# A change to a kernel

A Trainium2 kernel in Tile. Each change is traced through the code before it is run; then its result is given, and at the end why.

## The inputs

From the reference program:

~~~python
kernel_name = 'mk_conv_attn_hybrid_d2_conv_nchw128_340f67'
~~~

The reference program's inputs, by name, type and shape:

~~~text
x: float32 [8, 128, 64, 64]
L0_conv_W_in: float32 [128, 512]
L0_conv_conv_w: float32 [256, 2]
L0_conv_conv_b: float32 [256]
L0_conv_W_x: float32 [256, 40]
L0_conv_W_dt: float32 [8, 256]
L0_conv_b_dt: float32 [256]
L0_conv_A_log: float32 [256, 16]
L0_conv_D: float32 [256]
L0_conv_W_out: float32 [256, 128]
L0_conv_gn_gamma: float32 [128]
L0_conv_gn_beta: float32 [128]
L1_attn_W1: float32 [256, 16]
L1_attn_b1: float32 [16]
L1_attn_w2: float32 [16, 1]
L1_attn_b2: float32 [1]
L1_ffn_gate_w: float32 [64, 128]
L1_ffn_gate_b: float32 [64]
L1_ffn_weight1: float32 [64, 129, 512]
L1_ffn_weight2: float32 [64, 513, 128]
~~~

## The kernel

This version passes the check below. Parts that the changes do not touch are left out, as marked.

~~~python
from contextlib import ExitStack
import concourse.bass as bass
import concourse.tile as tile
from concourse import mybir
from concourse.bass import ds, ts
from concourse.masks import make_identity
from concourse._compat import with_exitstack
F32 = mybir.dt.float32
AF = mybir.ActivationFunctionType
ALU = mybir.AluOpType
AX = mybir.AxisListType
P = 128
CH = 512
NS = 16
# ... lines 15 to 52 left out
):
    nc = tc.nc
    B = x.shape[0]
    L = x.shape[2] * x.shape[3]
    NCH = L // CH
# ... lines 58 to 106 left out
    for at, lo, hi in ((0, DTR, DTR + NS), (32, DTR + NS, DTR + 2 * NS), (64, 0, DTR), (96, 0, DTR)):
        nc.sync.dma_start(wx[:, :, at : at + hi - lo], W_x[:, lo:hi].rearrange("(h p) m -> p h m", p=P))
# ... lines 109 to 131 left out
    with (
        tc.tile_pool(name="prep", bufs=1) as prep,
        tc.tile_pool(name="prep_psum", bufs=1, space=bass.MemoryType.PSUM) as pp,
    ):
# ... lines 136 to 166 left out
        for base, (lo, hi) in zip((0, 64, 96), GROUPS):
            for k in range(hi - lo):
                bits = spread[:, lo + k, base : base + (1 << (hi - lo))].rearrange("p (h t l) -> p h t l", t=2, l=1 << k)
# ... lines 170 to 202 left out
    def mamba(mw, small, psum):
# ... lines 204 to 324 left out
        def sums(c, h):
# ... lines 326 to 340 left out
        def store(c):
# ... lines 342 to 347 left out
            ch[c] = {key: v for key, v in ch[c].items() if key[0] == "hs"} | {"o": o}
# ... lines 349 to 433 left out
        for p in range(NC + NCH + 7):
# ... lines 435 to 438 left out
            def on(c, step, *args):
                if c is not None:
# ... lines 441 to 463 left out
            on(c4, sums, 0)
            on(c3, scan, 2)
            on(c3, outputs, 2)
            on(c4, sums, 1)
            on(c3, others)
            on(c3, vanish)
            on(c2, rounded)
            on(c8, tokens)
            on(c4, gated)
            on(c7, turn)
            on(c1, silu_x)
            on(c1, gate)
            if p < NC + 3:
                on(c5, normal)
            elif p == NC + 3:
                for c in range(NC - NCH, NC):
                    normal(c)
            on(c1, silu_z)
            if p <= NC + 3:
                nc.scalar.preload_act_table_set(LOG_EXP)
            on(c7, taken)
            on(c8, turn_back)
            on(c9, vectors)
            on(c4, back)
            on(c2, inputs)
            on(c4, store)
    def attend(aw, small, ap):
        tiles = []
        for b in range(B):
            for ic in range(NCH):
                d = NQ * ic
                row = [[(jb, 0, CH, 0)] for jb in range(d + 1)]
                row.insert(0 if ic % 2 else d + 1, [(d + 2, 2 * P, 2 * P, 2 * P)])
                row.append([(d + 1, P, 3 * P, P), (d + 3, 3 * P, P, 0)])
                tiles += [(b, ic, pieces) for pieces in row]
        per = len(tiles) // B
        U, V, tok, tt, lnf = {}, {}, {}, {}, {}
        den, num, av, mix, sums, m = {}, {}, {}, {}, {}, {}
        def off(i):
            return min(at for _, _, _, at in tiles[i][2])
        def rounds(cur, nxt):
            parts = [(i, which) for i, which in ((nxt, 0), (cur, 1)) if i is not None]
            for i, which in parts:
                s = "DN"[which]
                (den, num)[which][i] = (
                    ap.tile([P, 2, CH], F32, tag=f"{s}12", name=f"{s}12_{i}"),
                    ap.tile([P, CH], F32, tag=f"{s}0", name=f"{s}0_{i}"),
                )
            for g, ab, rows, k in ((1, 1, 0, 32), (2, 1, 64, 32), (0, 0, 0, 64)):
                for i, which in parts:
                    b, ic, pieces = tiles[i]
                    r = slice(rows + k * which, rows + k * (which + 1))
                    t12, t0 = (den, num)[which][i]
                    for jb, q, n, at in pieces:
                        nc.tensor.matmul(
                            t12[:, g - 1, at : at + n] if g else t0[:, at : at + n],
                            lhsT=V[b, jb // NQ][r, ab, ts(jb % NQ, P)],
                            rhs=U[b, ic][r, ab, q : q + n],
                            start=True,
                            stop=True,
                        )
        def room(k):
            mix[k] = aw.tile([P, 4, CH], F32, tag="mix", bufs=4, name=f"mix{k + 2}")
        def inverses(k, nxt, last):
            x = mix[k]
            if nxt is not None:
                lo = off(nxt)
                d12, d0 = den.pop(nxt)
                nc.scalar.activation(x[:, 1:3, lo:], d12[:, :, lo:], AF.Ln)
                nc.scalar.activation(x[:, 0, lo:], d0[:, lo:], AF.Ln)
            if nxt is not None and last is not None and off(nxt) == off(last):
                nc.scalar.activation(x[:, :, lo:], x[:, :, lo:], AF.Exp, scale=-1.0)
            else:
                if nxt is not None:
                    nc.scalar.activation(x[:, :3, lo:], x[:, :3, lo:], AF.Exp, scale=-1.0)
                if last is not None:
                    lo = off(last)
                    nc.scalar.activation(x[:, 3, lo:], x[:, 3, lo:], AF.Exp, scale=-1.0)
        def ratios(k):
            lo = off(k)
# ... lines 544 to 550 stand in the diff
                if jb >= NQ * ic:
                    e = mix[k + 1][:, 3, ds(at, P)]
# ... lines 553 to 560 stand in the diff
            if first:
                av[0] = ap.tile([P, CH], F32, tag="av", name=f"av{k}")
            for jb, q, n, at in pieces:
                nc.tensor.matmul(
                    av[0][:, q : q + n],
                    lhsT=tok[b, jb // NQ][:, jb % NQ, :],
                    rhs=mix[k + 1][:, 3, at : at + n],
# ... lines 568 to 577 stand in the diff
            st = small.tile([P, NQ, 6], F32, tag="st", name=f"st{n}")
            mv = small.tile([P, NQ, 2], F32, tag="lmv", name=f"lmv{n}")
            rs = small.tile([P, NQ], F32, tag="rs", name=f"rs{n}")
            for q in range(NQ):
                nc.vector.bn_stats(st[:, q, :], src[:, q, :])
            yield "v"
            for q in range(NQ):
                nc.vector.bn_aggr(mv[:, q, :], st[:, q, :])
            nc.vector.tensor_scalar(rs, mv[:, :, 1], EPS, None, ALU.add)
            yield "v"
            nc.scalar.activation(rs, rs, AF.Ln)
            nc.scalar.activation(rs, rs, AF.Exp, scale=-0.5)
            yield "v"
            for q in range(NQ):
                nc.vector.tensor_scalar(
                    dst[:, q, :], src[:, q, :], mv[:, q, 0:1], rs[:, q : q + 1], ALU.subtract, ALU.mult
                )
        def transposed(n, src, dst):
            yield "p"
            pb = bank(f"pb{n}")
            for q in range(NQ):
                nc.tensor.transpose(pb[:, ts(q, P)], src[:, q, :], ident)
            yield "v"
            nc.vector.tensor_copy(dst, pb)
        def bring(b, g):
            n = f"{b}_{g}"
            c = b * NCH + g
            u = U[b, g] = aw.tile([P, 2, CH], F32, tag="U", bufs=4, name=f"U{n}")
            v = V[b, g] = aw.tile([P, 2, CH], F32, tag="V", bufs=NCH + 1, name=f"V{n}")
            queues = (nc.scalar, nc.gpsimd) if c == 0 else (nc.sync, nc.sync)
            for ab, to, at, k in ((1, 0, 64, 32), (1, 64, 96, 32), (0, 0, 0, 64)):
                for which in range(2):
                    rows = slice(to + k * which, to + k * (which + 1))
                    queues[0].dma_start(u[rows, ab, :], uv_dram[c][0, at : at + k, :])
                    queues[1].dma_start(v[rows, ab, :], uv_dram[c][1 + which, at : at + k, :])
            t = tt[b, g] = aw.tile([P, NQ, P], F32, tag="tt", bufs=6, name=f"tt{n}")
            k = tok[b, g] = aw.tile([P, NQ, P], F32, tag="tok", bufs=NCH + 1, name=f"tok{n}")
            for r, dst in enumerate((t, k)):
                nc.sync.dma_start(dst.rearrange("p q c -> p (q c)"), k_dram[c][r])
        def finish(b, ic):
            n = f"{b}_{ic}"
            t = tt[b, ic]
            yield "v"
            for half in range(2):
                yield "p"
                pt = bank(f"pav{n}_{half}")[:, : 2 * (P + 1)].rearrange("p (q c) -> p q c", c=P + 1)
                for q in range(2):
                    nc.tensor.matmul(
                        pt[:, q, :], lhsT=sums[b, ic][:, ts(2 * half + q, P)], rhs=back, start=True, stop=True
                    )
                yield "v"
                rd = small.tile([P, 2], F32, tag="rd", name=f"rd{n}_{half}")
                nc.vector.tensor_scalar(rd, pt[:, :, P], tiny, None, ALU.add)
                nc.vector.reciprocal(rd, rd)
                for q in range(2):
                    k = 2 * half + q
                    nc.vector.scalar_tensor_tensor(
                        t[:, k, :], pt[:, q, :P], rd[:, q : q + 1], t[:, k, :], ALU.mult, ALU.add
                    )
            nc.sync.dma_start(t_dram[b][:, ts(ic, CH)], t.rearrange("p q c -> p (q c)"))
            sums.pop((b, ic))
            routing.append(route(b, ic))
            if ic == NCH - 1:
                routing.append(choose(b))
        def route(b, g):
            n = f"{b}_{g}"
            yield "v"
            if g == 0:
                m[b] = (
                    aw.tile([NE, L], F32, tag="m", name=f"m{b}"),
                    small.tile([NE, NCH, TOPK], F32, tag="cand", name=f"cand{b}"),
                )
            f = lnf[b, g] = aw.tile([P, NQ, P], F32, tag="lnf", bufs=NCH + 1, name=f"lnf{n}")
            yield from normalise(f"f{n}", tt.pop((b, g)), f)
            x = aw.tile([P, CH], F32, tag="xT", bufs=2, name=f"xf{n}")
            yield from transposed(f"f{n}", f, x)
            yield "p"
            pl = bank(f"pl{n}")
            nc.tensor.matmul(pl[:NE, :], lhsT=gwT, rhs=x, start=True, stop=True)
            yield "v"
# ... lines 658 to 660 left out
        def choose(b):
# ... lines 662 to 678 left out
            for h in range(NCH // 2):
                part = w[:, ts(h, 2 * CH)]
                nc.scalar.activation(part, part, AF.Exp, bias=mx[:, 0:1], accum_out=z[:, h : h + 1])
                for g in (2 * h, 2 * h + 1):
                    yield "v"
                    part = w[:, ts(g, CH)]
                    rest = aw.tile([NE, CH], F32, tag="rest", bufs=2, name=f"rest{n}_{g}")
# ... lines 686 to 695 left out
            if b == B - 1:
                mts = []
                for g, tag in enumerate(("D0", "N0", "av", "ms")):
# ... lines 699 to 702 left out
                    mT = aw.tile([P, 8, NE], F32, tag="mT", bufs=2, name=f"mT{n}_{g}")
                    (nc.scalar.copy if g % 2 else nc.vector.tensor_copy)(mT, pm)
                    mts.append(mT)
# ... lines 706 to 710 left out
            for g in range(NCH // 2):
# ... lines 712 to 716 left out
                mT = aw.tile([P, 8, NE], F32, tag="mT", bufs=2, name=f"mT{n}_{g}")
# ... lines 718 to 745 left out
        def halves(tag, bufs, name):
            return [aw.tile([P, 2, CH], F32, tag=tag, bufs=bufs, name=f"{name}_{i}") for i in range(2)]
        def fetch(g):
            if g % 6 == 5:
                first = [aw.tile([P, CH], F32, tag="tok", bufs=NCH + 1, name=f"wa{g}_{j}") for j in range(4)]
                second = [aw.tile([P, CH], F32, tag="tok", bufs=NCH + 1, name=f"wb{g}_{j}") for j in range(4)]
# ... lines 752 to 754 left out
            else:
                whole = aw.tile([P, 4, CH], F32, tag="mix", bufs=4, name=f"wa{g}")
# ... lines 757 to 763 left out
        def stand(g):
            pick = aw.tile([NE, 4, 32], F32, tag="pick", bufs=4, name=f"pick{g}")
            one = ident[:NE, :NE].rearrange("e (j g) -> e j g", g=NE // 4)[:, :, g]
            nc.gpsimd.tensor_copy(pick, one.unsqueeze(2).to_broadcast([NE, 4, 32]))
            vecs = aw.tile([P, 4, 4, B], F32, tag="vecs", bufs=2, name=f"vecs{g}")
# ... lines 769 to 773 left out
        def hidden(g):
# ... lines 775 to 784 left out
            hid = hids[g] = aw.tile([P, NH, P], F32, tag="hid", bufs=2, name=f"hid{g}")
            nc.scalar.activation(hid.rearrange("m h p -> m p h"), ph.rearrange("m (p h) -> m p h", h=NH), AF.Gelu)
        def turned(g):
# ... lines 788 to 791 left out
            hids[g] = aw.tile([P, NH, P], F32, tag="hidT", bufs=2, name=f"hidT{g}")
            nc.vector.tensor_copy(hids[g].rearrange("p h m -> p (h m)"), pt)
        def outs(g):
            po = ap.tile([P, CH], F32, tag=("av", "ms")[g % 2], name=f"po_e{g}")[:, :P]
# ... lines 796 to 801 left out
                        lhsT=hid[:, h, ts(j, 32)],
                        rhs=second[j][:, ts(h, P)],
                        start=False,
                        stop=h == NH - 1,
                    )
            if g % 4 == 0:
                outs4[0] = aw.tile([P, 4, P], F32, tag="lnf", bufs=NCH + 1, name=f"oall{g}")
            nc.vector.tensor_copy(outs4[0][:, g % 4, :], po)
            if g % 4 == 3:
                for j in range(4):
                    nc.gpsimd.dma_start(
                        oe_dram[:, NE // 4 * j + g - 3 : NE // 4 * j + g + 1, :], outs4[0][32 * j : 32 * j + B, :, :]
                    )
            if g == NE // 4 - 1:
                oe[0] = aw.tile([P, B, P], F32, tag="oe", name="oe")
                for half in range(2):
                    nc.gpsimd.dma_start(oe[0][64 * half : 64 * half + NE], oe_dram.rearrange("b e o -> e b o"))
        def gather(b):
            t, w = [], []
            for h in range(2):
                t.append(aw.tile([P, 4, CH], F32, tag="mix", bufs=4, name=f"tb{b}_{h}"))
                nc.sync.dma_start(t[h].rearrange("p k c -> p (k c)"), t_dram[b][:, ts(h, L // 2)])
                w.append(aw.tile([P, 2, CH], F32, tag="V", bufs=NCH + 1, name=f"mb{b}_{h}"))
                for half in range(2):
                    nc.sync.dma_start(
                        w[h][64 * half : 64 * half + NE].rearrange("e k c -> e (k c)"),
                        m_dram[b][:, ts(2 * half + h, 2 * CH)],
                    )
            return t, w
        def scatter(b, t, w):
            for u in range(2):
                r = [aw.tile([P, 2, CH], F32, tag="U", bufs=4, name=f"rb{b}_{u}_{half}") for half in range(2)]
                for k in range(2):
                    if k:
                        pf = [ap.tile([P, CH], F32, tag=tag, name=f"pf{b}_{u}_{tag}") for tag in ("D0", "N0")]
                    else:
                        pf = [
                            ap.tile([P, 2, CH], F32, tag=tag, name=f"pf{b}_{u}_{tag}")[:, 0, :]
                            for tag in ("D12", "N12")
                        ]
                    for half in range(2):
                        rows = slice(64 * half, 64 * half + NE)
                        nc.tensor.matmul(
                            pf[half], lhsT=oe[0][rows, b, :], rhs=w[u][rows, k, :], start=True, stop=False
                        )
                    for half in range(2):
                        for q in range(NQ):
                            nc.tensor.matmul(
                                pf[half][:, ts(q, P)],
                                lhsT=t[half][:, 2 * u + k, ts(q, P)],
                                rhs=ident,
                                start=False,
                                stop=q == NQ - 1,
                            )
                    nc.scalar.copy(r[0][:, k, :], pf[0])
                    nc.vector.tensor_copy(r[1][:, k, :], pf[1])
                for half in range(2):
                    nc.gpsimd.dma_start(
                        outf[b, :, ts(2 * half + u, 2 * CH)], r[half].rearrange("p k c -> p (k c)")
                    )
        def verdict():
            yield "v"
            most = small.tile([P, 1], F32, tag="most", name="most")
            nc.vector.tensor_reduce(most, faded.rearrange("p c h -> p (c h)"), AX.X, ALU.add)
            yield "p"
            total = bank("fade_total")
            nc.tensor.matmul(total[:1, :1], lhsT=most, rhs=ones[:, 0:1], start=True, stop=True)
            yield "v"
            flag = small.tile([1, 1], F32, tag="flag", name="fade_flag")
            nc.vector.tensor_scalar(flag, total[:1, :1], 0.0, None, ALU.is_equal)
            nc.vector.tensor_copy(flag_i, flag)
        finishing, routing = [], [verdict()]
        waits = {}
        def upcoming(lane):
            while lane:
                if id(lane[0]) not in waits:
                    waits[id(lane[0])] = next(lane[0], None)
                if waits[id(lane[0])] is not None:
                    return waits[id(lane[0])]
                del waits[id(lane[0])]
# ... lines 882 to 892 stand in the diff
        nc.scalar.preload_act_table_set(LOG_EXP)
        for g in range(3):
            bring(0, g)
        lanes = [finishing, routing]
        n = len(tiles)
        weighed = []
        for i in range(-2, n + 3):
            cur = i if 0 <= i < n else None
            nxt = i + 2 if i + 2 < n else None
            last = i - 1 if 0 <= i - 1 < n else None
            if 0 <= i < n:
                b, at = divmod(i, per)
                for more, g in begin.get(at, []):
                    if b + more < B:
                        bring(b + more, g)
            if i == -2:
# ... lines 909 to 929 stand in the diff
        nc.sync.dma_start(wb2, weight2[:, NH * P, :])
        rounds_ = NE // 4
# ... lines 932 to 939 stand in the diff
            if g < rounds_:
                if g + 1 < rounds_:
                    stand(g + 1)
                hidden(g)
            if 0 <= g - 1 < rounds_:
                turned(g - 1)
            if g >= 2:
                outs(g - 2)
                if g + 4 < rounds_:
                    fetch(g + 4)
        for b in range(2):
            ready[b] = gather(b)
        for b in range(B):
            scatter(b, *ready.pop(b))
            if b + 2 < B:
                ready[b + 2] = gather(b + 2)
    with (
        tc.tile_pool(name="mwork", bufs=1) as mw,
        tc.tile_pool(name="msmall", bufs=2) as small,
        tc.tile_pool(name="mpsum", bufs=1, space=bass.MemoryType.PSUM) as psum,
        tc.manual_schedule(),
    ):
        mamba(mw, small, psum)
    flag_i = const.tile([1, 1], mybir.dt.int32, name="fade_flag_i")
    with (
        tc.tile_pool(name="awork", bufs=1) as aw,
        tc.tile_pool(name="asmall", bufs=2) as small,
        tc.tile_pool(name="apsum", bufs=1, space=bass.MemoryType.PSUM) as ap,
        tc.manual_schedule(),
    ):
        attend(aw, small, ap)
    return nc.values_load(flag_i, min_val=0, max_val=1)
@with_exitstack
def general_path(
    ctx: ExitStack,
    tc: tile.TileContext,
    x: bass.AP,
    W_in: bass.AP,
    conv_w: bass.AP,
    conv_b: bass.AP,
    W_x: bass.AP,
    W_dt: bass.AP,
    b_dt: bass.AP,
    A_log: bass.AP,
    D: bass.AP,
    W_out: bass.AP,
    gn_gamma: bass.AP,
    gn_beta: bass.AP,
    W1: bass.AP,
    b1: bass.AP,
    w2: bass.AP,
    b2: bass.AP,
    gate_w: bass.AP,
    gate_b: bass.AP,
    weight1: bass.AP,
    weight2: bass.AP,
    out: bass.AP,
):
    nc = tc.nc
    B = x.shape[0]
    L = x.shape[2] * x.shape[3]
    NCH = L // CH
    NB = L // P
    xf = x.rearrange("b c h w -> b c (h w)")
    outf = out.rearrange("b c h w -> b c (h w)")
    ctx.enter_context(nc.allow_non_contiguous_dma(reason="small parameter vectors"))
    const = ctx.enter_context(tc.tile_pool(name="const", bufs=1))
    psum = ctx.enter_context(tc.tile_pool(name="psum", bufs=1, space=bass.MemoryType.PSUM))
    dram = ctx.enter_context(tc.tile_pool(name="dram", bufs=1, space=bass.MemoryType.DRAM))
    def ps_big(name):
        return psum.tile([P, 2, CH], F32, tag="big", bufs=2, name=name)
    def ps_one(name):
        return psum.tile([P, CH], F32, tag="one", bufs=4, name=name)
    ident = const.tile([P, P], F32, name="ident")
    make_identity(nc, ident)
    ones = const.tile([P, P], F32, name="ones")
    nc.gpsimd.memset(ones, 1.0)
    later = const.tile([P, P], F32, name="later")
    nc.gpsimd.affine_select(
        out=later, in_=ones, pattern=[[1, P]], compare_op=ALU.is_gt, fill=0.0, base=0, channel_multiplier=-1
# ... lines 1020 to 1087 left out
    with tc.tile_pool(name="work", bufs=1) as work, tc.tile_pool(name="small", bufs=2) as small:
        def pair(tag, name, bufs=2):
# ... lines 1090 to 1243 left out
        def attention(b, t, tok, xT):
# ... lines 1245 to 1261 left out
            IC = 2 * CH
            for ic in range(L // IC):
                pav = [ps_one(f"pav{b}_{ic}_{i}") for i in range(2)]
                pdn = [ps_one(f"pdn{b}_{ic}_{i}") for i in range(2)]
                njb = (ic + 1) * (IC // P)
                def weights(jb, psc):
                    off = max(0, jb * P - ic * IC)
                    e = work.tile([P, IC], F32, tag="hs", name=f"e{b}_{ic}_{jb}", bufs=2)
                    psf = psc.rearrange("p i c -> p (i c)")
                    nc.scalar.activation(e[:, off:], psf[:, off:], AF.Exp, bias=b2r)
                    if jb * P >= ic * IC:
                        nc.vector.tensor_tensor(e[:, ds(off, P)], e[:, ds(off, P)], later, ALU.mult)
                    for i in range(2):
                        lo = max(off, i * CH)
                        if lo >= (i + 1) * CH:
                            continue
                        last = jb == ic * (IC // P) + (i + 1) * (CH // P) - 1
                        for acc, lhsT in ((pav[i], tok[:, jb, :]), (pdn[i], ones)):
                            nc.tensor.matmul(
                                acc[:, lo - i * CH :], lhsT=lhsT, rhs=e[:, lo : (i + 1) * CH], start=jb == 0, stop=last
                            )
                pending = None
                for jb in range(njb):
                    off = max(0, jb * P - ic * IC)
                    psc = ps_big(f"psc{b}_{ic}_{jb}")
                    for n in range(16):
                        s, q = divmod(n, 4)
                        th = work.tile([P, IC], F32, tag=("da", "db")[n % 2], name=f"th{b}_{ic}_{jb}_{n}", bufs=2)
                        col = jb * 16 + 4 * q + s
                        nc.scalar.activation(
                            th[:, off:], f[:, ic * IC + off : (ic + 1) * IC], AF.Tanh, bias=gb[:, col : col + 1]
                        )
                        for i in range(2):
                            lo = max(off, i * CH)
                            if lo < (i + 1) * CH:
                                nc.tensor.matmul(
                                    psc[ts(q, 32), i, lo - i * CH :],
                                    lhsT=w2z[:, s, :],
                                    rhs=th[:, lo : (i + 1) * CH],
# ... lines 1301 to 1303 left out
                        if n == 3 and pending is not None:
# ... lines 1305 to 1307 left out
                for i in range(2):
                    r = work.tile([P, CH], F32, tag="hc", name=f"r{b}_{ic}_{i}", bufs=2)
# ... lines 1310 to 1312 left out
                    cols = ds(ic * IC + i * CH, CH)
# ... lines 1314 to 1364 left out
    with tc.tile_pool(name="moe", bufs=1) as moe:
# ... lines 1366 to 1376 left out
        for g in range(NE // EG):
            w1t, w2t = [], []
            for i in range(EG // EL):
# ... lines 1380 to 1387 left out
                w1t.append(wa)
                w2t.append(wb)
# ... lines 1390 to 1428 left out
def attention_groups(nc, pool):
    same = pool.tile([NS, NS], F32, name="same")
    nc.gpsimd.memset(same, 1.0)
    for lo, hi in GROUPS[1:]:
        right = same[:, lo:]
        nc.gpsimd.affine_select(
            out=right, in_=right, pattern=[[0, NS - lo]], compare_op=ALU.is_ge, fill=0.0, base=-lo, channel_multiplier=1
        )
        left = same[:, :lo]
        nc.gpsimd.affine_select(
            out=left, in_=left, pattern=[[0, lo]], compare_op=ALU.is_ge, fill=0.0, base=lo - 1, channel_multiplier=-1
# ... lines 1440 to 1443 left out
def fractions_hold(tc, W1, b1, w2, b2):
    nc = tc.nc
    with (
        tc.tile_pool(name="guard", bufs=1) as pool,
        tc.tile_pool(name="guard_psum", bufs=1, space=bass.MemoryType.PSUM) as psum,
    ):
        same, size = attention_groups(nc, pool)
# ... lines 1451 to 1467 left out
        sums = psum.tile([NS, 1], F32, name="bsum")
        nc.tensor.matmul(sums, lhsT=same, rhs=b, start=True, stop=True)
        nc.vector.tensor_copy(bound[:, 2:3], sums)
# ... lines 1471 to 1473 left out
        for i, (lo, hi) in enumerate(GROUPS):
            nc.vector.tensor_reduce(top[:, i : i + 1], rows[:, lo:hi], AX.X, ALU.max)
# ... lines 1476 to 1492 left out
        for i, (lo, hi) in enumerate(GROUPS):
            nc.vector.tensor_scalar(
                worst[:, i : i + 1], total[:, i : i + 1], FRACTION_MAX - 0.6931472 * (hi - lo), None, ALU.is_le
# ... lines 1496 to 1529 left out
def kernel(**inputs):
# ... lines 1531 to 1537 left out
    for name in _INS:
        a = _np.ascontiguousarray(inputs[name])
        arrays[f"in_{name}_dram"] = a
        args.append(nc.dram_tensor(f"in_{name}_dram", a.shape, _mybir.dt.from_np(a.dtype), kind="ExternalInput").ap())
    shape = tuple(inputs["x"].shape)
    args.append(nc.dram_tensor("out_0_dram", shape, _mybir.dt.float32, kind="ExternalOutput").ap())
# ... lines 1544 to 1547 left out
~~~

## The check

Each version is built for the chip and then run in the instruction-level simulator with its race detector on. The run must end, and the outputs must be finite and agree with the reference within bounds. A version can fail by a data race, a semaphore race, a deadlock, NaN or inf, wrong values, a read of memory that it has not written, or a refusal by the build. The simulator fills memory that was never written with NaN and refuses most reads of bytes that still belong to an earlier tile. Tile gives a tile its slot at its first write; tiles of one tag take their slots in the order in which the code first writes them, while other ready work may be reordered; a deadlock over slots is found when the kernel is built.

## Change 1, to the kernel above

~~~diff
--- before.py
+++ after.py
@@ -544,7 +544,6 @@
             r, (n12, n0) = mix[k - 2], num.pop(k)
             nc.vector.tensor_tensor(r[:, 1:3, lo:], r[:, 1:3, lo:], n12[:, :, lo:], ALU.mult)
             nc.vector.tensor_tensor(r[:, 0, lo:], r[:, 0, lo:], n0[:, lo:], ALU.mult)
-            nc.gpsimd.tensor_tensor(mix[k + 1][:, 3, lo:], r[:, 1, lo:], r[:, 2, lo:], ALU.add)
         def causal(k):
             _, ic, pieces = tiles[k]
             for jb, _, _, at in pieces:
@@ -553,8 +552,9 @@
                     nc.vector.tensor_tensor(e, e, later, ALU.mult)
         def scores(k):
             lo = off(k)
-            s = mix[k + 1][:, 3, lo:]
-            nc.vector.tensor_tensor(s, s, mix[k - 2][:, 0, lo:], ALU.add)
+            r = mix[k - 2]
+            nc.vector.tensor_tensor(r[:, 1, lo:], r[:, 1, lo:], r[:, 2, lo:], ALU.add)
+            nc.gpsimd.tensor_tensor(mix[k + 1][:, 3, lo:], r[:, 0, lo:], r[:, 1, lo:], ALU.add)
         def weigh(k):
             b, ic, pieces = tiles[k]
             first, last = pieces[0][0] == 0, len(pieces) == 2
@@ -568,10 +568,11 @@
                     start=first,
                     stop=last and jb == pieces[-1][0],
                 )
-            if last:
-                sums[b, ic] = aw.tile([P, CH], F32, tag="sums", name=f"sums{k}")
-                nc.vector.tensor_copy(sums[b, ic], av[0])
-                finishing.append(finish(b, ic))
+            return (b, ic) if last else None
+        def take(b, ic):
+            sums[b, ic] = aw.tile([P, CH], F32, tag="sums", name=f"sums{b}_{ic}")
+            nc.vector.tensor_copy(sums[b, ic], av[0])
+            finishing.append(finish(b, ic))
         def bank(name):
             return ap.tile([P, CH], F32, tag="ms", name=name)
         def normalise(n, src, dst):
@@ -882,11 +883,9 @@
                 done.append(lane.pop(0))
             return None
         done = []
-        def advance(kind, most):
-            for lane in lanes:
-                if most and upcoming(lane) == kind:
-                    waits[id(lane[0])] = next(lane[0], None)
-                    most -= 1
+        def advance(some):
+            for lane in some:
+                waits[id(lane[0])] = next(lane[0], None)
         def busy():
             return any(upcoming(lane) is not None for lane in lanes)
         begin = {124: [(1, 0)], 128: [(1, 1)], 132: [(1, 2)], 10: [(0, 3)], 24: [(0, 4)], 44: [(0, 5)], 66: [(0, 6)], 92: [(0, 7)]}
@@ -909,21 +908,28 @@
                 room(-2)
             if i < n:
                 room(i + 1)
-            advance("v", 3)
+            kinds = [(lane, upcoming(lane)) for lane in lanes]
             rounds(cur, nxt)
             if nxt is not None or last is not None:
                 inverses(i, nxt, last)
-            if i >= 2 and i - 2 < n:
+            order = []
+            if i >= 3 and i - 3 not in weighed:
+                order = [i - 3] if off(i - 3) == 0 or tiles[i - 4][:2] == tiles[i - 3][:2] else [i - 2, i - 3]
+                weighed = order
+            at_once = i - 2 in order
+            if at_once:
                 causal(i - 2)
             if cur is not None:
                 ratios(cur)
+            complete = [k for k in map(weigh, order) if k is not None]
+            advance([lane for lane, kind in kinds if kind == "p"][:1])
+            if i >= 2 and i - 2 < n and not at_once:
+                causal(i - 2)
+            advance([lane for lane, kind in kinds if kind == "v"])
+            if cur is not None:
                 scores(cur)
-            if i >= 3 and i - 3 not in weighed:
-                order = [i - 3] if off(i - 3) == 0 or tiles[i - 4][:2] == tiles[i - 3][:2] else [i - 2, i - 3]
-                for k in order:
-                    weigh(k)
-                weighed = order
-            advance("p", 1)
+            for key in complete:
+                take(*key)
         wb1 = aw.tile([NE, NH * P], F32, tag="wb1", name="wb1")
         nc.sync.dma_start(wb1, weight1[:, P, :])
         wb2 = aw.tile([NE, P], F32, tag="wb2", name="wb2")
@@ -932,8 +938,8 @@
         for g in range(6):
             fetch(g)
         while busy():
-            advance("v", 3)
-            advance("p", 1)
+            for kind in "vp":
+                advance([lane for lane in lanes if upcoming(lane) == kind])
         hids, outs4, oe, ready, stands = {}, [None], {}, {}, {}
         stand(0)
         for g in range(rounds_ + 2):
~~~

### Trace

1. The diff in order.
 - `ratios`: loses the GpSimd add into `mix[k + 1][:, 3]`.
 - `scores`: a Vector add of `r[:, 1]` and `r[:, 2]` in place, then a GpSimd add of `r[:, 0]` into `mix[k + 1][:, 3]` (tag "mix", 4 slots).
 - `weigh`: returns `(b, ic)` for a last tile. `take` now makes the "sums" tile, copies `av[0]` and appends `finish`.
 - `advance`: takes a list of lanes and moves each by one step.
 - Main loop: `kinds` is read at the top of the trip. Weighing comes first, then one "p" lane, `causal`, the "v" lanes, `scores` and last `take`.
 - Tail: `while busy()` advances "v" lanes, then "p" lanes.

2. The new adds. Are the operands legal, and is "mix" written in order? Everything in `scores` is fp32 in SBUF, so GpSimd touches no PSUM. `ratios(cur)` has scaled `r[:, 0..2, lo:]` earlier in the trip. In trip i the first write of `mix[i+1]` needs the slot of `mix[i-3]`, whose last uses are `scores(i-1)` and `weigh(i-4)`, both in trip i-1. At i = 10 that is mix[11] over mix[7], last read by `scores(9)` and `weigh(6)`. Four live tiles, four slots: closed by `bufs=4`.

3. Does `inverses` still find column 3 written? In trip i it applies Exp to `mix[i][:, 3]`, which `scores(i-1)` wrote in the previous trip. The Ln writes touch columns 0 to 2 only. Tile tracks the cross-engine dependency. Closed.

4. `causal` against `weigh`. Normally `weigh(i-3)` reads `mix[i-2][:, 3]`, masked by `causal(i-3)` in trip i-1. For a pair `[i-2, i-3]`, `at_once` runs `causal(i-2)` before the weighing. In the next trip i-3 is in `weighed`, so `order = []`, and `causal` runs on the new i-2. `causal` runs once for every tile, before its matmul. Closed by `if at_once: causal(i - 2)`.

5. `take` uses `av[0]` after all weighs of the trip. Could a pair have replaced `av[0]` already? A pair occurs only where i-3 is the first tile of an odd `ic` (off 256). The preceding group's last tile has off 0 and was weighed alone in trip i-1, so its `take` was issued at the end of that trip. `av[0]` is therefore the right tile.

6. Geometry for the lanes. `begin` names g up to 7, and `gather` indexes four blocks of `2 * CH` columns, so NCH = 8. With NQ = 4, each row has 4·ic + 3 tiles: 3, 7, 11, 15, 19, 23, 27, 31, so `per` = 136. `for b in range(2): ready[b] = gather(b)` means at least two batches. Batch 0, ic = 7 holds tiles 105 to 135. Batch 1, ic = 0 holds 136, 137, 138, and ic = 1 starts at 139.

7. Lane speed. The old trip ran `advance("v", 3)` at the top and `advance("p", 1)` at the end, each asking `upcoming` afresh, so a lane could take a "v" and the following "p" step in one trip. Now `kinds` is fixed at the top, and a lane is in either the "p" list or the "v" list: one step per trip. `finish` yields v, p, v, p, v, so it needs five trips. Its second-half matmul, `lhsT=sums[b, ic][:, ts(2 * half + q, P)]` with half = 1, runs in the fourth.

8. Is "sums" free when the next `take` comes? The tag has no `bufs` argument and `awork` has `bufs=1`: one slot.
 - First groups: tile 2 is weighed at i = 5 and taken at its end. Steps follow at 6 v, 7 p, 8 v, 9 p. Tile 9 is taken at i = 12. Free in time.
 - A middle pair: tile 54 is taken at 57, and its second matmul is at 61. The next take is at 80. Free.
 - The batch boundary: tile 135 is weighed and taken at i = 138. Step v at 139, p (half 0) at 140, v at 141, p (half 1) at 142. `lanes = [finishing, routing]` gives finishing priority for "p", so it is not later, but it cannot be earlier than 142.
 - Tile 136 is weighed at 139 and 137 at 140 (off 256, but same group as 136, so alone). Tile 138 is weighed at 141: its pieces have `at` = 128 and 0, so off is 0 and `order = [138]`. Its two pieces make it last, and `take(1, 0)` runs at the end of trip 141.

 So `nc.vector.tensor_copy(sums[b, ic], av[0])` for (1, 0) is written in trip 141, while the read of the (0, 7) tile in the same slot is issued in trip 142.

9. Can the later matmul overtake and free the slot? In trip 142, i-3 = 139 is the first tile of ic = 1, with off 256 and a different group from 138, so `order = [140, 139]`. `weigh(140)` makes a fresh `av` tile. Tag "av" also has one slot, in a pool with `bufs=1`. Its first matmul must wait until the copy in `take(1, 0)` has read the old `av`. That matmul precedes the half-1 matmul in TensorE program order, since `map(weigh, order)` comes before the "p" advance. The Trainium skill states that MATMULs start and complete in program order. The cycle is closed: the copy waits for the release of sums (0, 7), that release waits for the half-1 matmul, that matmul sits behind `weigh(140)`, and `weigh(140)` waits for the copy. `tc.manual_schedule()` governs this block, and nothing printed moves the matmul forward.

10. Did the passing timing escape this? Formerly finish (0, 7) was appended in trip 138, took v and half-0 p in 139, and v and half-1 p in 140. The write of sums (1, 0) came in 141, one trip after the last read. The slower lane removes that margin.

11. Remaining places. "tt" has six slots. (1, 5) is brought at trip 180 over (0, 7), whose finish starts at 139, so that leaves room. The number of steps in `choose` is partly left out, so the slack of (1, 6) at trip 202 stays open. The tail loop moves one list at a time, recomputed per kind, and no later `take` competes there.

12. Weighing. The adds, masks and `av` handling hold up. The one-slot "sums" tile is requested in trip 141 before its previous holder's last reader, issued in 142, and TensorE order shuts the loop. It depends on no timing, and a slot cycle is found when the kernel is built, so it comes before any value is computed. The forecast is a deadlock.

Verdict before the run: it deadlocks (chance of passing: 4 in 100).

### Result

The version deadlocked.

~~~text
DeadlockException: Deadlock detected!
Tile sums1_0_14216 (needed by I-14217, InstTensorCopy from kernel.py::574) is waiting for a slot of tag 'sums' of pool 'awork' (bufs=1); all of that tag's slots are held by sums0_7_14142.
Tile av140_14234 (needed by I-14235, InstMatmult from kernel.py::564) is waiting for a slot of tag 'av' of pool 'apsum' (bufs=1); all of that tag's slots are held by av136_14160.
If the tiles on a line above must be live at the same time, raise bufs= for their tag or give some of them another tag.
  line 1550, in kernel: with _tile.TileContext(nc) as tc:
~~~

## Trying a fix

Steps 8 and 9 found this: sums1_0 waits for sums0_7, while av140 waits for av136, whose copy fills sums1_0. The half-1 matmul must precede `take(1, 0)`; dropping `finish`'s empty first "v" step supplies that without another buffer.

~~~diff
--- before.py
+++ after.py
@@ -619,5 +619,4 @@
             n = f"{b}_{ic}"
             t = tt[b, ic]
-            yield "v"
             for half in range(2):
                 yield "p"
~~~

Half 0 moves to trip 139, its Vector reads to 140 and half 1 to 141, before `take(1, 0)` and before `weigh(140)` in 142. The one "sums" slot then frees in order. No space is added. The "ms" slot stays safe: a routing read of it comes before that trip's `take`. The left-out steps of `choose` and the "tt" slack at trip 202 remain the main risk, along with a value fault that the deadlock hid. Chance of passing: 85 in 100.

The patched version passed the check.

The run confirms that the cycle is gone, that no other fault shows in the check, and that "ms", "tt" and the left-out steps of `choose` did no harm; the patched version was not run on a chip. The patch cures the fault and adds no buffer. It gives up only the idle trip between the copy and the half-0 matmul. Half 1 and the next `take` now share trip 141, in that order. Against this cycle the half-1 matmul had only to come before `weigh(140)` on TensorE; a place before `take(1, 0)`, which the try asks for, is more than that.

## Why change 1 failed

A tile gets a one-slot tag's slot only after the last use of the old holder. That use must therefore not stand, on an in-order engine, behind work that waits for the new tile. The slot rule is Tile's; the order comes from the code under `tc.manual_schedule()`. Before the change, a lane could take a "v" and the next "p" in one trip, which put the last read ahead of the next write.

On a chip. The build stops while the instructions are being ordered, so no program exists and nothing reaches a chip.

The trace in hindsight. Steps 8 and 9 decided it. Step 6 gave them the tile numbers and step 7 the pace of the lane, and those counts hold when recounted. Step 1 is loose where it puts weighing first: `rounds`, `inverses`, `ratios` and, for a pair, `causal` come before it. The forecast did not rest on that.

Step 9 rested on the code order being kept on TensorE under `tc.manual_schedule()`; the result bears that out. Step 11 left the slack of "tt" open because of left-out lines in `choose`. The patched version, in which each `finish` takes one step fewer, shows no deadlock there.

To carry over. When a change moves the steps of a side lane to other loop trips, recount for each tag the trip of a tile's last use against the trip of the first write that takes over its slot, where the groups are shortest (here the batch boundary). Where the use comes later, check whether it stands, on its engine, behind work that itself waits for the new write.
